# A change to a kernel

A Trainium2 kernel in raw Bass. Each change is traced through the code before it is run; then its result is given, and at the end why.

## The inputs

The reference program's inputs, by name, type and shape:

~~~text
x: float32 [4, 1024, 256]
ctx_768: float32 [4, 77, 192]
mask_BxS2_bk0: bool [4, 77]
g_xattn: float32 [2]
g_ffn: float32 [2]
L0_xattn_ln_x_g: float32 [192]
L0_xattn_ln_x_b: float32 [192]
L0_xattn_ln_l_g: float32 [256]
L0_xattn_ln_l_b: float32 [256]
L0_xattn_qn_g: float32 [64]
L0_xattn_kn_g: float32 [64]
L0_xattn_Wq: float32 [256, 256]
L0_xattn_Wkv: float32 [512, 192]
L0_xattn_Wlkv: float32 [512, 256]
L0_xattn_Wo: float32 [256, 256]
L0_xattn_bo: float32 [256]
L0_ffn_Wr: float32 [256, 64]
L0_ffn_br: float32 [64]
L0_ffn_Wup: float32 [64, 256, 64]
L0_ffn_bup: float32 [64, 64]
L0_ffn_Wgate: float32 [64, 256, 64]
L0_ffn_bgate: float32 [64, 64]
L0_ffn_Wdown: float32 [64, 64, 256]
L0_ffn_bdown: float32 [64, 256]
L1_xattn_Wq: float32 [256, 1024]
L1_xattn_Wk: float32 [192, 1024]
L1_xattn_Wv: float32 [192, 1024]
L1_xattn_Wo: float32 [1024, 256]
L1_xattn_bo: float32 [256]
L1_ffn_clip_x: float32 [1]
L1_ffn_clip_down: float32 [1]
L1_ffn_w_gate: float32 [704, 256]
L1_ffn_w_up: float32 [704, 256]
L1_ffn_w_down: float32 [256, 704]
~~~

## The kernel

This version passes the check below. Parts that the changes do not touch are left out, as marked.

~~~python
from contextlib import ExitStack
import concourse.bass as bass
from concourse import mybir
ALU = mybir.AluOpType
ACT = mybir.ActivationFunctionType
F32 = mybir.dt.float32
F16 = mybir.dt.float16
BF16 = mybir.dt.bfloat16
U32 = mybir.dt.uint32
U8 = mybir.dt.uint8
X = mybir.AxisListType.X
EPS = 1e-5
# ... lines 13 to 18 left out
    def wait_ge(self, name, value):
        if value > self.passed.get(name, 0):
            self.e.wait_ge(self.sems[name], value)
            self.passed[name] = value
# ... lines 23 to 67 left out
def build(nc, I, out):
    ctx = ExitStack()
    with ctx:
        emit(nc, I, out, ctx)
def emit(nc, I, out, ctx):
    S = Counted(nc, ctx)
# ... lines 74 to 79 left out
    xv = I["x"].rearrange("(i p) d -> p i d", p=128)
# ... lines 81 to 83 left out
    def bank(i, n=1):
        return ps[:, i, :] if n == 1 else ps[:, i:i + n, :].rearrange("p b n -> p (b n)")
# ... lines 86 to 90 left out
    L = area(BASE, WORDS)
# ... lines 92 to 102 left out
    KAc, KBc, KM = L.take([4, 4, 77], F16), L.take([4, 4, 77], F16), L.take([4, 77], F16)
# ... lines 104 to 120 left out
    MX, MC = L.take([4, 8]), L.take([4, 8])
    RD = [L.take([4]) for _ in range(2)]
    SETS = []
    for _ in range(2):
        at = L.at
        KQ = [L.take([4, 1024], F16) for _ in range(4)] + [[L.take([8, 4, 65], F16) for _ in range(2)]]
        SETS.insert(0, (at, L.at, KQ))
    assert SETS[0][0] <= WORDS - 8192
    R = area(SETS[0][0], SETS[0][1])
    WL, WC, WO = R.take([2, 768]), R.take([2, 512]), R.take([2, 256])
    U = area(SETS[1][0], SETS[1][1])
    WA, WB, TT = U.take([8, 256]), U.take([2, 1024]), U.take([8, 308])
    cT = U.take([2, 308])
    s0_ = U.at
    SM = [[U.take([4, 308], F16) for _ in range(2)] for _ in range(2)]
    U = area(s0_, SETS[1][1])
    SV = [[U.take([4, 256], F16) for _ in range(2)] for _ in range(2)]
    UF = [area(SETS[1][1] - 308 * (z + 1), SETS[1][1]).take([308]) for z in range(2)]
    assert s0_ + 4 * 616 <= SETS[1][1] - 616
    R = area(q0_, q0_ + 4096)
# ... lines 141 to 145 left out
    T_ = area(TOP, WORDS)
    stg, SC, B1, B2 = T_.take([4096]), T_.take([2048]), T_.take([2048]), T_.take([2048])
    FS_at = T_.at
    SCt, SCt2 = [v.rearrange("p (j h e) -> p j h e", h=2, e=64) for v in (SC, T_.take([2048]))]
# ... lines 150 to 165 left out
    STG = [stg[:, 1024 * i:1024 * i + 1024] for i in range(4)]
# ... lines 167 to 173 left out
    L = area(BASE, TOP)
# ... lines 175 to 180 left out
    PT = [[L.take([10, 128], F16) for _ in range(2)] for _ in range(3)]
# ... lines 182 to 187 left out
    K_ = area(TOP + 5024, WORDS)
    XH = [K_.take([4, 256]) for _ in range(6)] + [Z.take([4, 256]) for _ in range(2)]
    raw = area(TOP + 5024 + 2048, WORDS)
    wg, wu, wd = raw.take([6, 256]), raw.take([6, 256]), raw.take([2, 704])
    L = area(AFTER, TOP)
    WG, WU, WDq = L.take([2, 704], BF16), L.take([2, 704], BF16), L.take([6, 256], BF16)
    sw, s, am, rw = L.take([16]), L.take([24]), L.take([32]), L.take([16])
    H = area(BASE, H_end).take([6, 4096])
    L = area(TOP, TOP + 5024)
    XQ = [L.take([2, 512], BF16) for _ in range(2)]
    FSb = [L.take([512]) for _ in range(2)]
    Y2 = [L.take([4, 256]) for _ in range(2)]
    mg, nmg = L.take([1]), L.take([1])
    SD, dg = L.take([256]), L.take([128])
    hm, sgx = L.take([48]), L.take([12])
    HQ = [area(v, v + 1536).take([6, 512], BF16) for v in HQ_at]
# ... lines 204 to 227 stand in the diff
            n = 72 * b + t
            o += [(n, "SC", b, t), (n + 1.1, "LO", b, t), (n + LAG + 0.9, "GA", b, t)]
        for tg in range(2):
            p = 72 * b + 36 * tg + 35 + LAG + 1
            o += [(p + 1.6, "PA", b, tg, 0), (p + 3.6, "PB", b, tg, 0), (p + 5.6, "PA", b, tg, 1), (p + 7.6, "PB", b, tg, 1)]
        return o
    def routing():
        o = [(0, "RW")]
        for n in range(8):
            p = 216 + (2 + 6.5 * n if n < 6 else 54 if n == 6 else 90)
            o += [(p, "RA", n), (p + 2.5, "RB", n), (p + 4, "RT", n, 0), (p + 4.5, "RT", n, 1), (p + 6, "RC", n), (p + 8, "RD", n)]
        o += [(216 + 32, "SP", 0)]
        ex = [(lv, k) for lv in range(10) for k in range(lv + 1)]
        o += [(216 + 33.5 + 1.5 * n, "SX", 0) + x for n, x in enumerate(ex[:SORT_EARLY])]
        o[0] = (215.5, "RW")
        return [(x[0] + 0.4,) + x[1:] for x in o]
# ... lines 244 to 251 left out
        tg, r = divmod(t, 36)
# ... lines 253 to 255 left out
    for c in range(4):
        for nm, D in (("Wup", UP), ("Wgate", GT)):
            for k in range(2):
                W1JOBS.append((I[nm][128 * k:128 * k + 128, 1024 * c:1024 * c + 1024],
                               D[0][:, k, 1024 * c:1024 * c + 1024], D[1][:, k, 1024 * c:1024 * c + 1024]))
    for c2 in range(8):
        W1JOBS.append((I["Wdown"][512 * c2:512 * c2 + 512, :].rearrange("(c p) d -> p c d", p=128),
# ... lines 263 to 275 left out
    PTL = PT
# ... lines 277 to 306 left out
    for n, (g, c, early) in enumerate(UNITS):
# ... lines 308 to 310 left out
    for src in range(2):
        SIDE += [("round", src, c) for c in (0, 2, 4)]
        SIDE += [("flip", src, k, c0) for k in range(2) for c0 in (0, 4)]
# ... lines 314 to 342 left out
    def tensor(e):
        W = Lane(e, S, "pe_own")
        empty = {b: [] for b in range(8)}
        def claim(*banks):
            for b in banks:
                for name, n in empty[b]:
# ... lines 349 to 358 left out
        for k in range(2):
            mm(bank(0)[:, 0:512], rep(lb[:, k:k + 1], [128, 128]), WL[:, k, 0:512], k == 0, k == 1)
            m = mm(bank(1)[:, 0:256], rep(lb[:, k:k + 1], [128, 128]), WL[:, k, 512:768], k == 0, k == 1)
        m.then_inc(S["first"], 1)
        empty[0] = empty[1] = [("bias", 1)]
        W.wait_ge("const", 5)
        def C0():
# ... lines 366 to 369 left out
            empty[6] = [("bias", 2)]
        def C2():
# ... lines 372 to 376 left out
            empty[4], empty[5] = [("cact", 1), ("ctl", 1)], [("cact", 2), ("ctl", 2)]
        def C3(b):
            bk = 6 + b % 2
            claim(bk)
            W.wait_ge("cact", 2)
            W.wait_ge("ctl", 2)
            W.wait_ge("wsplit", 2)
            for k, n in ((0, 128), (1, 64)):
                m = mm3(bank(bk)[0:77, :], (CTh[0:n, k, b, :], CTl[0:n, k, b, :]), (WCh[0:n, k, :], WCl[0:n, k, :]),
                        k == 0, k == 1)
            m.then_inc(S["first"], 1)
            empty[bk] = [("ckv", 2 * b + 2)]
        def C5(b):
            bk = 4 + b % 2
            claim(bk)
            W.wait_ge("kcn", b + 1)
            for h in range(4):
                m = tp(bank(bk)[:, 77 * h:77 * h + 77], KC[0:77, b, h, :], ident[0:77, 0:77])
            m.then_inc(S["first"], 1)
            empty[bk] = [("cact", 6 + b + 1), ("ctl", 2 + b + 1)]
# ... lines 397 to 403 stand in the diff
            empty[bk] = [("t1e", 8 * ph + c + 1)]
        def PU(i):
            if i < 32:
                h = 4 * (i // 4 % 4) + i % 4
# ... lines 408 to 425 stand in the diff
                W.wait_ge("xn", 4 * n + t + 1)
                m = tp(bank(bk)[:, 128 * t:128 * t + 128], src[:, t, 128 * k:128 * k + 128], ident)
            m.then_inc(S["xT"], 1)
            empty[bk] = [("xTh", 2 * n + k + 1), ("xTl", 2 * n + k + 1)]
        def TU(b, tg, k):
            turned(xh, k, k, 2 * b + tg)
        def PJ(b, tg, t):
            g = 2 * b + tg
            bk = 2 * (t % 2)
            claim(bk, bk + 1)
            W.wait_ge("xTh", 2 * g + 2)
            W.wait_ge("xTl", 2 * g + 2)
            W.wait_ge("wsplit", 1)
            for k in range(2):
                L_ = (XTh[:, k, 128 * t:128 * t + 128], XTl[:, k, 128 * t:128 * t + 128])
                mm3(bank(bk), L_, (WLh[:, k, 0:512], WLl[:, k, 0:512]), k == 0, k == 1)
                m = mm3(bank(bk + 1)[:, 0:256], L_, (WLh[:, k, 512:768], WLl[:, k, 512:768]), k == 0, k == 1)
            m.then_inc(S["pj"], 1)
            empty[bk] = empty[bk + 1] = [("qkv", 2 * (4 * g + t + 1))]
        def TR(b, tg, k):
# ... lines 446 to 452 left out
            m.then_inc(S["tr"], 1)
            empty[bk] = [("qa" if w else "ka", 4 * g + h + 1), ("ql" if w else "kb", 4 * g + h + 1)]
        def MXT_(b, h, j):
            KA, KB, QA, QB, V = SETS[b % 2][2]
# ... lines 457 to 461 left out
            if j == 2:
                W.wait_ge("km", 4 * b + h + 1)
                for i in range(8):
                    m = mm(bank(bk + i // 4)[:, 77 * (i % 4):77 * (i % 4) + 77], QA[0:64, h, 128 * i:128 * i + 128],
                           KM[0:64, h, :], True, True)
# ... lines 467 to 471 left out
            empty[bk] = empty[bk + 1] = [("mxr", m_ + 1)]
        def QBT(b, h):
# ... lines 474 to 480 left out
            empty[bk] = [("qm", 4 * b + h + 1)]
        def SCO(b, t):
            n = 72 * b + t
            _, tg, h, c = steps(n)
            KA, KB, QA, QB, V = SETS[b % 2][2]
# ... lines 486 to 496 left out
            mm(bank(bk)[0:nk_], lb_, QB[0:65, h, q0:q0 + 512], False, True).then_inc(S["sc"], 1)
            empty[bk] = [("p", n + 1)]
        def GA(b, t_):
            n = 72 * b + t_
            _, tg, h, c = steps(n)
            V = SETS[b % 2][2][4]
            sl, bk = n % 8, 6 + h % 2
            nk_ = 128 if c < 8 else 77
            v = [x[:, c, h, :] for x in V] if c < 8 else [VCh[0:77, b, h, :], VCl[0:77, b, h, :]]
            if c == 0:
                claim(bk)
                W.wait_ge("vh", 8 * b + 8)
# ... lines 509 to 522 left out
            empty[bk] = [("o", 8 * b + 4 * tg + h + 1)]
        def PA(b, tg, j):
# ... lines 525 to 531 left out
            empty[7] = [("oth", 2 * g + j + 1), ("otl", 2 * g + j + 1)]
        def PB(b, tg, j):
# ... lines 534 to 540 left out
            empty[7] = [("x1", 4 * g + 2 * j + 1)]
        def RT(g, k):
            turned(xh, k, k, 8 + g)
        def RC(g):
# ... lines 545 to 554 left out
            empty[2 + z] = [("rls", 2 * g + 1)]
        def SPT(p):
            for q in range(2):
# ... lines 558 to 562 left out
                empty[q] = [("fb", 2 * p + q + 1)]
        do = {"C0": C0, "C2": C2, "C3": C3, "C5": C5, "PT": PT, "PU": PU, "PV": PV, "TU": TU, "PJ": PJ, "TR": TR, "MX": MXT_,
              "QB": QBT, "SC": SCO, "GA": GA, "PA": PA, "PB": PB, "RT": RT, "RC": RC, "SP": SPT}
        for x in ORDER:
            if x[0] in do:
                do[x[0]](*x[1:])
# ... lines 569 to 577 left out
        def early(n, gate):
# ... lines 579 to 582 left out
            if gate:
                wide(GT, n, g, c, 6 + n % 2, "gt")
                empty[6 + n % 2] = [("gev", n + 1)]
            else:
                wide(UP, n, g, c, 4 + n % 2, "up")
                empty[4 + n % 2] = [("sil", n + 1)]
        def count(s_):
            T_ = 2 if s_ == 0 else 8
# ... lines 591 to 593 left out
        def rank_equal():
# ... lines 595 to 600 left out
            empty[2] = [("routed", 4)]
# ... lines 602 to 606 left out
        def shares(q):
# ... lines 608 to 613 left out
            empty[q % 2] = [("fD", q + 1)]
        def share(q):
            W.wait_ge("fD", q + 1)
            for h in range(2):
# ... lines 618 to 622 left out
                empty[bk] = [("fsc", 2 * q + h + 1), ("fl", 2 * q + h + 1)]
        SPT(1)
        for q in range(4):
# ... lines 626 to 631 left out
            empty[bk] = [("sS", q + 1)]
# ... lines 633 to 648 left out
        def widen(w, turned_before):
# ... lines 650 to 657 left out
            empty[w % 2] = [("sil", w + 1)]
        def narrow(n):
# ... lines 660 to 677 left out
            if c == 31:
                empty[b0], empty[b0 + 1] = [("my", DONE[g] + 1)], [("my", DONE[g] + 2)]
        just_turned, wide_last = False, EARLY - 1
        for x in EXPERTS:
            if x[0] == "widen":
                n, wide_last = x[1:]
                widen(wide_last, just_turned)
                empty[2 + wide_last % 2] = [("hf", 2 * n + 1)]
# ... lines 686 to 691 left out
        def sim(i):
# ... lines 693 to 697 left out
            for n, (n0, n1) in enumerate(SL):
# ... lines 699 to 702 left out
                empty[n] = [("sf", 3 * i + n + 1)]
            m.then_inc(S["sim"], 1)
        def gather1(j):
            b, T_ = j // 8, PTL[j % 3]
            claim(6)
            W.wait_ge("ph", 3 * j + 3)
# ... lines 709 to 714 left out
            empty[6] = [("y1", j + 1)]
        def flip(j):
            W.wait_ge("pn", j + 1)
            for n, c0 in enumerate((0, 4, 8)):
                claim(3 + n)
                for c in range(c0, min(c0 + 4, 10)):
                    r_ = 128 if c < 9 else 80
                    m = tp(bank(3 + n)[0:r_, 128 * (c - c0):128 * (c - c0) + 128], LP[j % 3][:, 128 * c:128 * c + r_], ident)
                m.then_inc(S["pf"], 1)
                empty[3 + n] = [("ph", 3 * j + n + 1), ("pl", 3 * j + n + 1)]
        def side(x):
            if x[0] == "flip":
                src, k, c0 = x[1:]
                claim(7)
                W.wait_ge("wq", 6 * src + 6)
                for c in range(c0, 4 if c0 == 0 else 6):
                    r_ = 128 if c < 5 else 64
                    m = tp(bank(7)[:, 128 * (c - c0):128 * (c - c0) + r_], (wg, wu)[src][0:r_, c, 128 * k:128 * k + 128],
                           ident[0:r_, 0:r_])
                m.then_inc(S["wt"], 1)
                empty[7] = [("wc", 4 * src + 2 * k + c0 // 4 + 1)]
            elif x[0] == "flipd":
# ... lines 737 to 744 left out
                empty[7] = [("wc", 9 + x[1] // 2)]
# ... lines 746 to 756 left out
        def whole_max(n):
# ... lines 758 to 762 left out
            empty[7] = [("wmd", 3 * n + 3)]
        def whole(g):
            W.wait_ge("xq", g + 1)
            for k in range(2):
# ... lines 767 to 770 left out
                empty[6 + k] = [("xqe", 2 * g + k + 1)]
# ... lines 772 to 774 left out
        for n in range(48):
# ... lines 776 to 783 left out
            empty[n % 3], empty[3 + n % 3] = [("fsl", n + 1)], [("fh", n + 1)]
# ... lines 785 to 791 left out
        for g in range(8):
# ... lines 793 to 802 left out
            empty[b0] = empty[b0 + 1] = [("y2", g + 1)]
    def vector(e):
        W = Lane(e, S, "dve_own")
        def tt(o, a, b, op):
            return e.tensor_tensor(o, a, b, op)
# ... lines 808 to 828 left out
        def normed(dst, g, done="xn"):
            for i in range(4 * g, 4 * g + 4):
                ts(dst[:, i % 4, :], xs[:, i, :], mv[:, i, 0:1], rst[:, i:i + 1], ALU.subtract,
                   ALU.mult).then_inc(S[done], 1)
        def turned_lo(XTh_, XTl_, k, bk, n):
            W.wait_ge("xTh", 2 * n + k + 1)
            tt(XTl_[:, k, :], bank(bk), XTh_[:, k, :], ALU.subtract).then_inc(S["xTl"], 1)
        def WLT():
# ... lines 837 to 839 left out
            for k in range(2):
                m = ts(WL[:, k, :], WL[:, k, :], lg[:, k:k + 1], None, ALU.mult)
            W.after(W.own(m))
            for k in range(2):
                m = cp(WLh[:, k, :], WL[:, k, :])
            W.after(W.own(m))
            for k in range(2):
                m = tt(WLl[:, k, :], WL[:, k, :], WLh[:, k, :], ALU.subtract)
            m.then_inc(S["wsplit"], 1)
        def C0():
# ... lines 850 to 862 left out
            ts(mc[0:77], mc[0:77], 1.0, 1e30, ALU.subtract, ALU.mult)
# ... lines 864 to 866 left out
        def C1():
# ... lines 868 to 870 left out
            for b in range(4):
                ts(cx[0:77, b, :], cx[0:77, b, :], cmv[0:77, b, 0:1], crs[0:77, b:b + 1], ALU.subtract,
                   ALU.mult).then_inc(S["cxn"], 1)
            for k in range(2):
# ... lines 875 to 880 left out
                tt(WOl[:, k, :], WO[:, k, :], WOh[:, k, :], ALU.subtract)
                m = tt(WCl[0:n, k, :], WC[0:n, k, :], WCh[0:n, k, :], ALU.subtract)
# ... lines 883 to 886 left out
        def C2():
            for k, bk, n in ((0, 4, 128), (1, 5, 64)):
                h, l = CTh[0:n, k].rearrange("p b j -> p (b j)"), CTl[0:n, k].rearrange("p b j -> p (b j)")
                W.wait_ge("cact", k + 1)
                tt(l, bank(bk)[0:n, 0:308], h, ALU.subtract).then_inc(S["ctl"], 1)
        def C3(b):
# ... lines 893 to 900 left out
        def square(b):
            W.wait_ge("cact", 2 + b + 1)
            red(css[0:77, b, :], csq[0:77], ALU.add).then_inc(S["css"], 1)
        def C4():
            square(3)
            W.wait_ge("ckv", 8)
            a = W.own(cp(VCh[0:77, :, :, 0:64], VC[0:77]))
            W.wait_ge("css", 5)
            ts(css[0:77], css[0:77], 1.0 / 64, 1e-16, ALU.mult, ALU.max).then_inc(S["css"], 1)
            W.after(a)
            tt(VCl[0:77, :, :, 0:64], VC[0:77], VCh[0:77, :, :, 0:64], ALU.subtract)
            W.wait_ge("const", 7)
            for b in range(4):
                tt(KC[0:77, b].rearrange("p h (u d) -> p h u d", u=2), rep(KR[0:77, b].unsqueeze(2), [77, 4, 2, 64]),
                   rep(css[0:77, b, :].unsqueeze(2).unsqueeze(3), [77, 4, 2, 64]), ALU.mult).then_inc(S["kcn"], 1)
        def C5(b):
# ... lines 917 to 922 stand in the diff
            stats(g, folded=True)
        def NO(b, tg):
            g = 2 * b + tg
            W.wait_ge("rstd", g + 1)
            W.wait_ge("xT", 2 * g)
            normed(xh, g)
        def TU(b, tg, k):
            turned_lo(XTh, XTl, k, k, 2 * b + tg)
        def EV(b, tg, t):
            n = 8 * b + 4 * tg + t + 1
            bk = 2 * (t % 2)
            W.wait_ge("pj", n)
            W.wait_ge("nk", 2 * (2 * b + tg))
            tt(QK[:, t].rearrange("p w d -> p (w d)"), bank(bk), bL[:, 0:512], ALU.add).then_inc(S["qkv"], 1)
            W.wait_ge("vl", n - 2)
            tt(V32[t % 2].rearrange("p h d -> p (h d)"), bank(bk + 1)[:, 0:256], bL[:, 512:768], ALU.add).then_inc(S["qkv"], 1)
            if t:
                squares(b, tg, t - 1)
        def squares(b, tg, t):
            W.wait_ge("sq", 8 * b + 4 * tg + t + 1)
            red(SS[tg][:, t, :], SQ, ALU.add).then_inc(S["ss"], 1)
        def RN(b, tg):
            squares(b, tg, 3)
            W.wait_ge("ss", 8 * b + 4 * tg + 4)
            ts(SS[tg], SS[tg], 1.0 / 64, 1e-16, ALU.mult, ALU.max).then_inc(S["ssv"], 1)
            if tg == 0 and b < 2:
# ... lines 949 to 956 stand in the diff
                e.memset(V[0][:, :, :, 64], 1.0)
                e.memset(V[1][:, :, :, 64], 0.0)
        def NR(b, tg):
            W.wait_ge("rn", 2 * b + tg + 1)
            for w in (1, 0):
                W.wait_ge("tr", 8 * (2 * b + tg) - 4 * w)
                tt(ND[:, :, 4 * w:4 * w + 4, 0:64], QK[:, :, 4 * w:4 * w + 4, :], rep(SS[tg][:, :, 4 * w:4 * w + 4].unsqueeze(3), [128, 4, 4, 64]), ALU.mult).then_inc(S["nk"], 1)
        def TR(b, tg, k):
            KA, KB, QA, QB, V = SETS[b % 2][2]
            w, h = divmod(k, 4)
            n, bk, c0 = 8 * b + 4 * tg + h + 1, k % 4, 512 * tg
            if w == 0:
                W.wait_ge("ka", n)
                tt(KB[0:64, h, c0:c0 + 512], bank(bk)[0:64], KA[0:64, h, c0:c0 + 512], ALU.subtract).then_inc(S["kb"], 1)
            else:
                W.wait_ge("qa", n)
                stt(QA[64:128, h, c0:c0 + 512], bank(bk)[64:128], g2[64:128], QA[64:128, h, c0:c0 + 512], ALU.mult,
                    ALU.subtract).then_inc(S["ql"], 1)
        def KMT(b, h):
            KA, KB, QA, QB, V = SETS[b % 2][2]
            W.wait_ge("mx", 36 * (b - 1) + 9 * h + 3)
            W.wait_ge("cact", 10)
            W.after(W.own(tt(KM[0:64, h, :], KAc[0:64, b, h, :], mb[0:64, 77 * b:77 * b + 77], ALU.mult)))
            W.wait_ge("ka", 8 * b + h + 1)
            stt(KM[0:64, h, :], mn[0:64, 77 * b:77 * b + 77], KA[0:64, h, 0:1], KM[0:64, h, :], ALU.mult,
                ALU.add).then_inc(S["km"], 1)
            W.wait_ge("qa", 8 * b + 5 + h)
            cp(QB[0:64, h, :], QA[0:64, h, :]).then_inc(S["qc"], 1)
        def MXT_(b, h, j):
# ... lines 986 to 992 left out
            else:
                red(MX[:, h, j - (j > 2):j - (j > 2) + 1], v, ALU.max).then_inc(S["mxr"], 1)
        def NEG(b, h):
            W.wait_ge("mxr", 36 * b + 9 * h + 9)
            W.after(W.own(tt(MX[:, h, :], MX[:, h, :], MC[:, h, :], ALU.max)))
            ts(MN[:, h, :], MX[:, h, :], -1.0, None, ALU.mult).then_inc(S["mn"], 1)
        def GA(b, t):
# ... lines 1000 to 1006 left out
            W.after(W.own(e.reciprocal(RD[h % 2], acc[:, :, 64])))
            W.wait_ge("py", 4 * g - 1)
            tt(O[:, :, 64 * h:64 * h + 64], acc[:, :, 0:64], rep(RD[h % 2].unsqueeze(2), [128, 4, 64]),
               ALU.mult).then_inc(S["o"], 1)
        def PA(b, tg, j):
            g = 2 * b + tg
            W.wait_ge("oth", 2 * g + j + 1)
            tt(OTl, bank(7).rearrange("p (t n) -> p t n", t=4), OTh, ALU.subtract).then_inc(S["otl"], 1)
# ... lines 1015 to 1022 left out
        def RW():
            W.wait_ge("w1", 48)
            W.after(W.own(cp(WR[0], wr)))
            tt(WR[1], wr, WR[0], ALU.subtract).then_inc(S["wrs"], 1)
        def RA(g):
# ... lines 1028 to 1035 left out
        def RC(g):
# ... lines 1037 to 1042 left out
            tt(lgt[z], lgt[z], rep(rsm[z][:, 0:4].unsqueeze(2), [128, 4, 64]), ALU.subtract).then_inc(S["rls"], 1)
        def RD_(g):
# ... lines 1045 to 1053 left out
            if done:
                m.then_inc(S[done], 1)
            else:
                W.after(W.own(m))
        def spread(c0, c1, k, src, dst, done=None):
            sv, dv = [v[:, c0:c1].rearrange("p (n a k) -> p n a k", a=2, k=k) for v in (src, dst)]
            exchange(sv[:, :, 0, :], sv[:, :, 1, :], dv[:, :, 0, :], dv[:, :, 1, :], done)
        def mirror(c0, c1, k, src, dst):
            sv, dv = [v[:, c0:c1].rearrange("p (n w) -> p n w", w=2 * k) for v in (src, dst)]
            exchange(sv[:, :, 0:k], sv[:, :, k:2 * k][:, :, ::-1], dv[:, :, 0:k], dv[:, :, k:2 * k])
        def SX(p, lv, k):
            n = lv * (lv + 1) // 2 + k
            src, dst = (B1, B2) if n % 2 == 0 else (B2, B1)
            if n == 0:
                W.wait_ge("fb", 2 * p + 2)
            if k == 0:
# ... lines 1070 to 1076 stand in the diff
            if x[0] in do:
                do[x[0]](*x[1:])
        W.wait_ge("rsc", 8)
        W.wait_ge("w1", 112)
        W.after(W.own(cp(BD[0], bd)))
        tt(BD[1], bd, BD[0], ALU.subtract)
        W.after(W.own(cp(dup[:, 0:64], ident[:, 0:64])))
        a = W.own(tt(dup[:, 0:64], dup[:, 0:64], ident[:, 64:128], ALU.add))
        b_ = W.own(e.memset(low, 0.0))
        W.after(a)
        cp(dup[:, 64:128], dup[:, 0:64])
        W.after(b_)
        cp(low[:, 64:128], ident[:, 0:64])
        def group_norm(g):
            W.wait_ge("xT", 2 * (16 + g))
            normed(mxh, g % 8)
# ... lines 1093 to 1100 left out
        for n, (lv, k) in enumerate([(lv, k) for lv in range(10) for k in range(lv + 1)]):
# ... lines 1102 to 1139 left out
        for s_ in range(11):
            T_ = 2 if s_ == 0 else 8
# ... lines 1142 to 1156 left out
        W.after(W.own(tt(cum, cum, tot, ALU.subtract)))
# ... lines 1158 to 1172 left out
        ts(GTB, SC, TH[:, 0:1], None, ALU.is_gt).then_inc(S["routed"], 1)
        W.after(W.own(ts(EQ, SC, TH[:, 0:1], None, ALU.is_equal)))
        e.tensor_tensor_scan(CS, rep(ones[:, 0:1], [128, 2048]), EQ, 0.0, ALU.mult, ALU.add).then_inc(S["routed"], 1)
        W.wait_ge("cnt", 13)
        W.after(W.own(tt(msm[:, 2:3], TH[:, 1:2], bank(0)[:, 0:1], ALU.subtract)))
        W.after(W.own(tt(msm[:, 3:4], msm[:, 2:3], bank(1)[:, 0:1], ALU.subtract)))
        W.after(W.own(stt(EQ, CS, msm[:, 3:4], EQ, ALU.is_le, ALU.mult)))
        W.after(W.own(tt(EQ, EQ, GTB, ALU.add)))
        tt(EQ, EQ, SC, ALU.mult).then_inc(S["routed"], 1)
        def share_lo(n):
            q, h = divmod(n, 2)
            c0 = 2048 * h + 512 * q
            W.wait_ge("fsc", n + 1)
            tt(FS[64:128, c0:c0 + 512], bank(2 + n % 2)[64:128], FS[64:128, c0:c0 + 512], ALU.subtract).then_inc(S["fl"], 1)
# ... lines 1187 to 1205 left out
        def low_half(n):
            W.wait_ge("hh", n + 1)
            tt(Hl[n % 3], HQ4[n % 4], Hh[n % 3], ALU.subtract).then_inc(S["hl"], 1)
# ... lines 1209 to 1250 left out
        def side(x):
# ... lines 1252 to 1262 left out
            elif x[0] == "round":
# ... lines 1264 to 1270 left out
                for r_, v in at:
                    ts(v, v, MAGIC, 127.0, ALU.subtract, ALU.min).then_inc(S["wq"], 1)
        for x in ATTEND:
# ... lines 1274 to 1312 left out
            elif x[0] == "rest":
                j = x[1]
                for n, (r_, u0, c0, c1) in enumerate(((128, 0, 0, 4), (128, 0, 4, 8), (128, 0, 8, 9), (80, 1, 9, 10))):
                    bk = min(n, 2)
                    W.wait_ge("ph", 3 * j + bk + 1)
                    m = tt(PT[j % 3][1][0:r_, c0:c1, :],
                           bank(3 + bk)[0:r_, 128 * u0:128 * (u0 + c1 - c0)].rearrange("p (c t) -> p c t", t=128),
                           PT[j % 3][0][0:r_, c0:c1, :], ALU.subtract)
# ... lines 1321 to 1381 left out
        for g in range(8):
# ... lines 1383 to 1386 left out
            ts(HQ[g % 2][0:64, 5, :], H[0:64, 5, 512 * g:512 * g + 512], MAGIC, None, ALU.subtract).then_inc(S["qhb"], 1)
# ... lines 1388 to 1390 left out
    def scalar(e):
        W = Lane(e, S, "act_own")
        def fn(o, i, f, bias=0.0, scale=1.0):
            return e.activation(o, i, f, bias=bias, scale=scale)
        def turned_hi(XTh_, k, bk, n):
            W.wait_ge("xT", 2 * n + k + 1)
            e.copy(XTh_[:, k, :], bank(bk)).then_inc(S["xTh"], 1)
        def load(name, dst, src):
            e.dma_start(dst, src).then_inc(S[name], 16)
        load("gate", gat[:, 0:2], I["g_xattn"].partition_broadcast(128))
        load("gate", gat[:, 2:4], I["g_ffn"].partition_broadcast(128))
        load("wB", cx[0:77], I["ctx"].rearrange("b j c -> j b c"))
        for k in range(2):
            n = 128 - 64 * k
            load("wB", WC[0:n, k, :], I["WkvT"][128 * k:128 * k + n, :])
            load("wB", cb[0:n, k:k + 1], I["ln_x_b"][128 * k:128 * k + n].unsqueeze(1))
            load("wB", cg[0:n, k:k + 1], I["ln_x_g"][128 * k:128 * k + n].unsqueeze(1))
        W.wait_ge("gate", 32)
        fn(gat[:, 4:8], gat[:, 0:4], ACT.Tanh).then_inc(S["gates"], 1)
        def C2():
            W.wait_ge("first", 3)
            for k, bk, n in ((0, 4, 128), (1, 5, 64)):
                e.copy(CTh[0:n, k].rearrange("p b j -> p (b j)"), bank(bk)[0:n, 0:308]).then_inc(S["cact"], 1)
        def C3(b):
            W.wait_ge("ckv", 2 * b + 1)
            W.wait_ge("css", 1 + b)
            fn(csq[0:77], KR[0:77, b], ACT.Square).then_inc(S["cact"], 1)
        def C5(b):
            W.wait_ge("first", 7 + b + 1)
            e.copy(KAc[:, b], bank(4 + b % 2)[:, 0:308].rearrange("p (h j) -> p h j", h=4)).then_inc(S["cact"], 1)
        def PT(ph, c):
            W.wait_ge("t1", 8 * ph + c + 1)
            e.activation(TT[:, c, :], bank(4 + c % 4)[:, 0:308], ACT.Copy, scale=1.0 if ph else 0.125).then_inc(S["t1e"], 1)
        def PU(i):
            u = i - 1
            if not 0 <= u < 32:
                return
# ... lines 1428 to 1436 stand in the diff
                return
            z = u // 4 % 2
            W.wait_ge("u", 33 + u)
# ... lines 1440 to 1460 stand in the diff
        def NR(b, tg):
            for w in range(2):
                W.wait_ge("nk", 2 * (2 * b + tg) + w + 1)
                v = ND[:, :, 4 - 4 * w:8 - 4 * w, :]
                e.copy(v[:, :, :, 64:128], v[:, :, :, 0:64]).then_inc(S["nk2"], 1)
        def TR(b, tg, k):
            KA, KB, QA, QB, V = SETS[b % 2][2]
            w, h = divmod(k, 4)
            n, bk, c0 = 8 * (2 * b + tg) + k + 1, k % 4, 512 * tg
            W.wait_ge("tr", n)
            if w == 0:
                e.copy(KA[:, h, c0:c0 + 512], bank(bk)).then_inc(S["ka"], 1)
            else:
                e.activation(QA[:, h, c0:c0 + 512], bank(bk), ACT.Copy, scale=g2).then_inc(S["qa"], 1)
        def QBT(b, h):
            QB = SETS[b % 2][2][3]
            W.wait_ge("mt", 4 * b + h + 1)
            e.copy(QB[64:65, h, :], bank(1 + 2 * (h % 2)).bitcast(F16)[64:65, :]).then_inc(S["qm"], 1)
        def SCO(b, t):
# ... lines 1480 to 1484 left out
                W.wait_ge("ctl", 6)
            W.wait_ge("ga", n - 7)
            W.wait_ge("sc", n + 1)
            fn(PH[n % 8][0:nk_], o, ACT.Exp, bias=bias)
            W.wait_ge("lo", n - 4)
            fn(P[n % 5][0:nk_], o, ACT.Exp, bias=bias).then_inc(S["p"], 1)
        def PA(b, tg, j):
            W.wait_ge("py", 4 * (2 * b + tg) + 2 * j + 1)
            e.copy(OTh, bank(7).rearrange("p (t n) -> p t n", t=4)).then_inc(S["oth"], 1)
        def RT(g, k):
            turned_hi(RXT[g % 2][0], k, k, 8 + g)
        def RC(g):
            W.wait_ge("rls", 2 * g + 2)
            fn(ex[g % 2], lgt[g % 2], ACT.Exp).then_inc(S["rex"], 1)
        def SPT(p):
# ... lines 1500 to 1506 stand in the diff
                do[x[0]](*x[1:])
        SPT(1)
        for q in range(4):
            W.wait_ge("sT", q + 1)
            e.copy(SC[:, 512 * q:512 * q + 512], bank(4 + q)).then_inc(S["sS"], 1)
        def weight(n):
            src, hi, lo = W1JOBS[n]
            z = (n + 1) % 4
            st = STG[z] if len(src.shape) == 2 else STG[z].rearrange("p (c d) -> p c d", c=4)
            W.wait_ge("g%d" % z, 16 * (n // 4 + 1))
            e.copy(hi, st).then_inc(S["wh"], 1)
        def group_turn(g, k, bk):
            turned_hi(MXT[g % 2][0], k, bk, 16 + g)
        def keep(n):
            W.wait_ge("gev", n + 1)
# ... lines 1522 to 1533 left out
        def share(q):
            for n in (2 * q, 2 * q + 1):
                h = n % 2
                c0 = 2048 * h + 512 * q
                W.wait_ge("fd", n + 1)
                e.copy(FS[:, c0:c0 + 512], bank(2 + n % 2))
                e.copy(FR[64 * h:64 * h + 64, 512 * q:512 * q + 512], bank(2 + n % 2)[64 * h:64 * h + 64]).then_inc(S["fsc"], 1)
# ... lines 1541 to 1557 left out
        def high_half(n):
            W.wait_ge("nar", n - 2)
            W.wait_ge("hf", 2 * n + 2)
            e.copy(Hh[n % 3], HQ4[n % 4]).then_inc(S["hh"], 1)
# ... lines 1562 to 1576 left out
        def side(x):
# ... lines 1578 to 1580 left out
            elif x[0] == "flip":
                src, k, c0 = x[1:]
                n = 4 * src + 2 * k + c0 // 4 + 1
                wdt = 512 if c0 == 0 else 192
                W.wait_ge("wt", n)
                e.copy((WG, WU)[src][:, k, 128 * c0:128 * c0 + wdt], bank(7)[:, 0:wdt]).then_inc(S["wc"], 1)
            elif x[0] == "flipd":
                c, src2 = x[1], bank(7).rearrange("p (u n) -> p u n", u=2)
                W.wait_ge("wt", 9 + c // 2)
                if c < 4:
                    e.copy(WDq[:, c:c + 2, :], src2).then_inc(S["wc"], 1)
                else:
                    e.copy(WDq[:, c, :], src2[:, 0, :])
                    e.copy(WDq[0:64, c + 1, :], src2[0:64, 1, :]).then_inc(S["wc"], 1)
        for x in ATTEND:
# ... lines 1596 to 1605 left out
            elif x[0] == "flip":
                j = x[1]
                W.wait_ge("av", j - 2)
                for n, (r_, u0, c0, c1) in enumerate(((128, 0, 0, 4), (128, 0, 4, 8), (128, 0, 8, 9), (80, 1, 9, 10))):
                    bk = min(n, 2)
                    W.wait_ge("pf", 3 * j + bk + 1)
                    m = e.copy(PTL[j % 3][0][0:r_, c0:c1, :],
                               bank(3 + bk)[0:r_, 128 * u0:128 * (u0 + c1 - c0)].rearrange("p (c t) -> p c t", t=128))
                    if n != 2:
                        m.then_inc(S["ph"], 1)
# ... lines 1616 to 1647 left out
    def gpsimd(e):
        W = Lane(e, S, "pool_own")
        def power(o, n, done):
            e.tensor_tensor(o, o, half[0:o.shape[0], 0:n], ALU.pow).then_inc(S[done], 1)
        e.memset(ident, 1.0).then_inc(S["const"], 1)
        W.wait_ge("const", 1)
        e.affine_select(out=ident, in_=ident, compare_op=ALU.is_equal, fill=0.0, base=0, pattern=[[-1, 128]],
                        channel_multiplier=1).then_inc(S["const"], 1)
        e.memset(ones, 1.0).then_inc(S["const"], 1)
        e.memset(zero, 0.0).then_inc(S["const"], 1)
        e.memset(half, -0.5).then_inc(S["const"], 1)
        W.wait_ge("const", 5)
        def C0():
            W.wait_ge("css", 1)
            power(crs[0:77], 4, "const")
        def C4():
            W.wait_ge("css", 6)
# ... lines 1665 to 1689 stand in the diff
            e.tensor_tensor(V[1][:, i, :, 0:64], V32[t % 2], V[0][:, i, :, 0:64], ALU.subtract).then_inc(S["vl"], 1)
        def RN(b, tg):
            W.wait_ge("ssv", 2 * b + tg + 1)
            power(SS[tg].rearrange("p i h -> p (i h)"), 32, "rn")
        def LO(b, t):
            n = 72 * b + t
            nk_ = 128 if steps(n)[3] < 8 else 77
            W.wait_ge("p", n + 1)
            e.tensor_tensor(PL[n % 8][0:nk_], P[n % 5][0:nk_], PH[n % 8][0:nk_], ALU.subtract).then_inc(S["lo"], 1)
        def RA(g):
            W.wait_ge("var", 8 + g + 1)
            power(rst[:, 4 * g:4 * g + 4], 4, "rstd")
        def RD_(g):
# ... lines 1703 to 1709 stand in the diff
        W.wait_ge("rsc", 8)
        W.after(W.own(e.memset(up64[0:64], 1.0)))
        e.affine_select(out=up64[0:64], in_=up64[0:64], compare_op=ALU.is_gt, fill=0.0, base=0, pattern=[[1, 64]],
                        channel_multiplier=-1).then_inc(S["const"], 1)
        e.iota(io[0:64], [[1, 64]], base=0, channel_multiplier=0, allow_small_or_imprecise_dtypes=True).then_inc(S["const"], 1)
        for n, (src, hi, lo) in enumerate(W1JOBS):
            z = (n + 1) % 4
            st = STG[z] if len(src.shape) == 2 else STG[z].rearrange("p (c d) -> p c d", c=4)
            W.wait_ge("wh", n + 1)
            e.tensor_tensor(lo, st, hi, ALU.subtract).then_inc(S["wl"], 1)
        def rstd(g, n, var, done):
            W.wait_ge(var, n + 1)
            power(rst[:, 4 * g:4 * g + 4], 4, done)
        rstd(0, 16, "var", "rstd")
        for x in ATTEND:
            if x[0] == "side" and x[1] == ("begin", 0):
# ... lines 1726 to 1749 left out
    def sync(e):
        W = Lane(e, S, "sp_own")
        def load(name, dst, src):
            e.dma_start(dst, src).then_inc(S[name], 16)
        load("wA", WL[:, :, 0:256], I["WqT"].rearrange("(k p) n -> p k n", p=128))
        load("wA", WL[:, :, 256:768], I["WlkvT"].rearrange("(k p) n -> p k n", p=128))
        for k in range(2):
            load("wA", lg[:, k:k + 1], I["ln_l_g"][128 * k:128 * k + 128].unsqueeze(1))
            load("wA", lb[:, k:k + 1], I["ln_l_b"][128 * k:128 * k + 128].unsqueeze(1))
        load("xin0", xs[:, 0:8, :], xv[:, 0:8, :])
        load("wB", WO, I["WoT"].rearrange("(k p) n -> p k n", p=128))
        load("wB", boB, I["bo0"].partition_broadcast(128))
        load("wB", mu, I["mask"].rearrange("b j -> (b j)").partition_broadcast(128))
        for b in range(4):
            load("wB", mcu[0:77, b:b + 1], I["mask"][b].unsqueeze(1))
        for k in range(2):
            load("wB", g2[64 * k:64 * k + 64, :], I["qn_g"].unsqueeze(1))
            load("wB", kg[64 * k:64 * k + 64, :], I["kn_g"].unsqueeze(1))
        for k, n in ((0, 128), (1, 64)):
# ... lines 1769 to 1790 stand in the diff
        for k in range(2):
            load("w1", wr[:, k, :], I["Wr"][128 * k:128 * k + 128, :])
        load("w1", brB, I["br"].partition_broadcast(128))
        W.wait_ge("rsc", 8)
        W.wait_ge("rsc2", 8)
        for k in range(2):
            load("w1", bd[64 * k:64 * k + 64, :], I["bdown"])
        load("w1", bup, I["bup"])
        load("w1", bgt, I["bgate"])
        for n, (src, hi, lo) in enumerate(W1JOBS):
            z = (n + 1) % 4
            st = STG[z] if len(src.shape) == 2 else STG[z].rearrange("p (c d) -> p c d", c=4)
            W.wait_ge("wl", n - 3)
            load("g%d" % z, st, src)
        W.wait_ge("routed", 1)
        load("swap", B2[0:64], B1[64:128])
# ... lines 1807 to 1830 left out
        for n, (g, c, _) in enumerate(UNITS):
# ... lines 1832 to 1844 left out
        load("w2", bo1B, I["bo1"].partition_broadcast(128))
        for dst, nm in ((wg, "wgate"), (wu, "wup")):
            load("w2", dst[:, 0:5, :], I[nm][0:640, :].rearrange("(c p) d -> p c d", p=128))
            load("w2", dst[0:64, 5, :], I[nm][640:704, :])
        load("w2", wd, I["wdown"].rearrange("(k p) i -> p k i", p=128))
        load("w2", s[:, 0:1], I["clip_x"].partition_broadcast(128))
        load("w2", s[:, 1:2], I["clip_down"].partition_broadcast(128))
# ... lines 1852 to 1876 left out
def kernel(**inputs):
# ... lines 1878 to 1905 left out
    arrays, I = {}, {}
    for k, a in A.items():
        arrays["in_" + k] = a
        I[k] = nc.dram_tensor("in_" + k, a.shape, mybir.dt.from_np(a.dtype), kind="ExternalInput").ap()
    o = nc.dram_tensor("out", (4096, 256), F32, kind="ExternalOutput").ap()
    build(nc, I, o)
    r = run_bass_kernel_spmd(nc, [arrays], core_ids=[0])
    return r.results[0]["out"].reshape(4, 1024, 256)
~~~

## The check

Each version is built for the chip and then run in the instruction-level simulator with its race detector on. The run must end, and the outputs must be finite and agree with the reference within bounds. A version can fail by a data race, a semaphore race, a deadlock, NaN or inf, wrong values, a read of memory that it has not written, or a refusal by the build. The simulator fills memory that was never written with NaN and refuses most reads of bytes that still belong to an earlier tile.

## Change 1, to the kernel above

~~~diff
--- before.py
+++ after.py
@@ -204,24 +204,25 @@
     LAG = 7
     def front(b):
         o = []
-        for tg, (st, no, tu, pj, rn, nr, tr) in enumerate(((0, 2, 3.5, 6.5, 12.3, 16, 19), (5, 8, 10.9, 17, 22.8, 27, 30))):
-            o += [(st, "ST", b, tg), (no, "NO", b, tg), (tu, "TU", b, tg, 0), (tu + 0.5, "TU", b, tg, 1)]
+        for tg, (st, no, tu, pj, vh, rn, nr, tr) in enumerate(((-4, -2, 0, (4, 6, 9, 11), (8.2, 8.5, 10.5, 12.5), 13.5, 17.5, 20.5),
+                                                              (0, 3, 12, (28, 30, 32, 34), (29.5, 31.5, 33.5, 35.5), 36.5, 40.5, 43.5))):
+            o += [(st, "ST", b, tg), (no, "NO", b, tg), (tu, "TU", b, tg, 0), (tu + 1, "TU", b, tg, 1)]
             for t in range(4):
-                o += [(pj + 1.3 * t, "PJ", b, tg, t), (pj + 1.3 * t + 1, "EV", b, tg, t)]
+                o += [(pj[t], "PJ", b, tg, t), (pj[t] + 1.2, "EV", b, tg, t), (vh[t], "VH", b, tg, t)]
             o += [(rn, "RN", b, tg), (nr, "NR", b, tg)]
-            o += [(tr + 0.6 * k, "TR", b, tg, k) for k in range(8)]
+            o += [(tr + 0.9 * k, "TR", b, tg, k) for k in range(8)]
         for h in range(4):
-            p = 35 + 11 * h
-            o += [(p - 2, "KM", b, h)] + [(p + 1.1 * m, "MX", b, h, m) for m in range(9)]
-            o += [(p + 10.3, "NEG", b, h), (p + 12.5, "QB", b, h)]
+            p = 52 + 9.5 * h
+            o += [(p - 2, "KM", b, h)] + [(p + 1.05 * m, "MX", b, h, m) for m in range(9)]
+            o += [(p + 10.2, "NEG", b, h), (p + 12.5, "QB", b, h)]
         return [(72 * (b - 1) + x[0] + 0.2,) + x[1:] for x in o]
     def setup():
         o = [(0.2, "WL"), (1, "C0"), (4.1, "C1"), (6, "C2")] + [(9 + 2 * b, "C3", b) for b in range(4)]
         o += [(18, "C4")] + [(20 + b, "C5", b) for b in range(4)]
         u = [("PT", 0, c) for c in range(8)] + [("PU", i) for i in range(34)]
         u += [("PT", 1, c) for c in range(8)] + [("PV", i) for i in range(66)]
-        o += [(8 + 63 * n / len(u),) + x for n, x in enumerate(u)]
-        return [(x[0] - 72 + 0.3,) + x[1:] for x in o]
+        o += [(12 + 64 * n / len(u),) + x for n, x in enumerate(u)]
+        return [(x[0] - 77 + 0.3,) + x[1:] for x in o]
     def back(b):
         o = []
         for t in range(72):
@@ -397,7 +398,7 @@
         def PT(ph, c):
             bk = 4 + c % 4
             claim(bk)
-            W.wait_ge("pw", 32 + 48 * ph + 48)
+            W.wait_ge("pw", 64 + 48 * ph)
             for k, n in ((0, 128), (1, 64)):
                 m = mm(bank(bk)[:, 0:308], WB[0:n, k, 128 * c:128 * c + 128], cT[0:n, k, :], k == 0, k == 1)
             m.then_inc(S["t1"], 1)
@@ -408,18 +409,20 @@
                 o, c, dk, bk = 64 * (h % 2), h // 2, i // 16, 4 + i % 4
                 claim(bk)
                 W.wait_ge("t1e", 8)
+                W.wait_ge("pw", 80)
                 m = mm(bank(bk)[:, 0:308], WA[o:o + 64, c, 128 * dk:128 * dk + 128], TT[o:o + 64, c, :], True, True)
                 m.then_inc(S["u"], 1)
-                empty[bk] = [("uh", i + 1)]
+                empty[bk] = [("ul", i // 2 + 1)] if i % 2 == 0 else [("uh", i + 1)]
         def PV(i):
             if i < 64:
                 h = 4 * (i // 4 % 4) + i % 4
                 o, c, b, bk = 64 * (h % 2), h // 2, i // 16, 4 + i % 4
                 claim(bk)
                 W.wait_ge("t1e", 16)
+                W.wait_ge("pw", 128)
                 m = mm(bank(bk)[0:77, 0:256], TT[o:o + 64, c, 77 * b:77 * b + 77], WA[o:o + 64, c, :], True, True)
                 m.then_inc(S["u"], 1)
-                empty[bk] = [("uh", 33 + i)]
+                empty[bk] = [("ul", 16 + i // 2 + 1)] if i % 2 == 0 else [("uh", 33 + i)]
         def turned(src, k, bk, n):
             claim(bk)
             for t in range(4):
@@ -917,6 +920,22 @@
             W.wait_ge("cact", 6 + b + 1)
             tt(KBc[0:64, b], bank(4 + b % 2)[:, 0:308].rearrange("p (h j) -> p h j", h=4)[0:64], KAc[0:64, b],
                ALU.subtract).then_inc(S["ctl"], 1)
+        def PU(i):
+            u = i - 1
+            if not 0 <= u < 32 or u % 2:
+                return
+            z, c0 = u // 4 % 2, 77 * (u % 4)
+            W.wait_ge("uh", u + 1)
+            tt(SM[z][1][:, :, c0:c0 + 77], bank(4 + u % 4)[:, 0:308].rearrange("p (b j) -> p b j", b=4),
+               SM[z][0][:, :, c0:c0 + 77], ALU.subtract).then_inc(S["ul"], 1)
+        def PV(i):
+            u = i - 1
+            if not 0 <= u < 64 or u % 2:
+                return
+            z = u // 4 % 2
+            W.wait_ge("uh", 33 + u)
+            tt(SV[z][1][0:77, u % 4, :], bank(4 + u % 4)[0:77, 0:256], SV[z][0][0:77, u % 4, :],
+               ALU.subtract).then_inc(S["ul"], 1)
         def ST(b, tg):
             g = 2 * b + tg
             W.wait_ge("xin%d" % b, 16)
@@ -949,8 +968,7 @@
                 KA, KB, QA, QB, V = SETS[b][2]
                 W.wait_ge("wsplit", 2)
                 if b == 1:
-                    W.wait_ge("u", 96)
-                    W.wait_ge("ul", 96)
+                    W.wait_ge("ulp", 48)
                     W.wait_ge("st0", 384)
                     W.wait_ge("st1", 384)
                 e.memset(KB[64:65], 1.0)
@@ -1070,7 +1088,7 @@
                 mirror(1024 * p, 1024 * p + 1024, 1 << lv, src, dst)
             else:
                 spread(1024 * p, 1024 * p + 1024, 1 << (lv - k), src, dst)
-        do = {"WL": WLT, "C0": C0, "C1": C1, "C2": C2, "C3": C3, "C4": C4, "C5": C5, "ST": ST, "NO": NO, "TU": TU, "EV": EV,
+        do = {"WL": WLT, "C0": C0, "C1": C1, "C2": C2, "C3": C3, "C4": C4, "C5": C5, "PU": PU, "PV": PV, "ST": ST, "NO": NO, "TU": TU, "EV": EV,
               "RN": RN, "NR": NR, "TR": TR, "KM": KMT, "MX": MXT_, "NEG": NEG, "GA": GA, "PA": PA, "PB": PB, "RW": RW, "RA": RA,
               "RB": RB, "RT": RT, "RC": RC, "RD": RD_, "SX": SX}
         for x in ORDER:
@@ -1428,9 +1446,11 @@
             z, c0 = u // 4 % 2, 77 * (u % 4)
             W.wait_ge("u", u + 1)
             W.wait_ge("st%d" % z, 32 * (u // 8))
-            e.copy(SM[z][0][:, :, c0:c0 + 77], bank(4 + u % 4)[:, 0:308].rearrange("p (b j) -> p b j", b=4))
-            W.wait_ge("ul", u - 1)
-            e.copy(UF[u % 2], bank(4 + u % 4)[:, 0:308]).then_inc(S["uh"], 1)
+            m = e.copy(SM[z][0][:, :, c0:c0 + 77], bank(4 + u % 4)[:, 0:308].rearrange("p (b j) -> p b j", b=4))
+            if u % 2:
+                W.wait_ge("ulp", u // 2 - 1)
+                m = e.copy(UF[u // 2 % 2], bank(4 + u % 4)[:, 0:308])
+            m.then_inc(S["uh"], 1)
         def PV(i):
             u = i - 1
             if not 0 <= u < 64:
@@ -1440,21 +1460,26 @@
             if u == 0:
                 W.wait_ge("st1", 128)
             W.wait_ge("st%d" % z, 128 + 32 * (u // 8))
-            e.copy(SV[z][0][0:77, u % 4, :], bank(4 + u % 4)[0:77, 0:256])
-            W.wait_ge("ul", 31 + u)
-            e.copy(UF[u % 2][0:77, 0:256], bank(4 + u % 4)[0:77, 0:256]).then_inc(S["uh"], 1)
+            m = e.copy(SV[z][0][0:77, u % 4, :], bank(4 + u % 4)[0:77, 0:256])
+            if u % 2:
+                W.wait_ge("ulp", 16 + u // 2 - 1)
+                m = e.copy(UF[u // 2 % 2][0:77, 0:256], bank(4 + u % 4)[0:77, 0:256])
+            m.then_inc(S["uh"], 1)
         def TU(b, tg, k):
             turned_hi(XTh, k, k, 2 * b + tg)
         def EV(b, tg, t):
-            V = SETS[b % 2][2][4]
-            i, n = 4 * tg + t, 8 * b + 4 * tg + t + 1
+            n = 8 * b + 4 * tg + t + 1
             W.wait_ge("qkv", 2 * n - 1)
             W.wait_ge("ss", n - 1)
             fn(SQ, QK[:, t], ACT.Square).then_inc(S["sq"], 1)
+        def VH(b, tg, t):
+            V = SETS[b % 2][2][4]
+            i, n = 4 * tg + t, 8 * b + 4 * tg + t + 1
             W.wait_ge("qkv", 2 * n)
             W.wait_ge("ga", 72 * (b - 1))
             if b == 1 and i == 0:
-                W.wait_ge("ul", 96)
+                W.wait_ge("ul", 48)
+                W.wait_ge("ulp", 48)
                 W.wait_ge("st0", 384)
                 W.wait_ge("st1", 384)
             e.copy(V[0][:, i, :, 0:64], V32[t % 2]).then_inc(S["vh"], 1)
@@ -1500,7 +1525,7 @@
             for q in range(2):
                 W.wait_ge("fp", 2 * p + q + 1)
                 e.copy(B1[:, 128 * (8 * p + 4 * q):128 * (8 * p + 4 * q) + 512], bank(q)).then_inc(S["fb"], 1)
-        do = {"C2": C2, "C3": C3, "C5": C5, "PT": PT, "PU": PU, "PV": PV, "TU": TU, "EV": EV, "NR": NR, "TR": TR, "QB": QBT, "SC": SCO,
+        do = {"C2": C2, "C3": C3, "C5": C5, "PT": PT, "PU": PU, "PV": PV, "TU": TU, "EV": EV, "VH": VH, "NR": NR, "TR": TR, "QB": QBT, "SC": SCO,
               "PA": PA, "RT": RT, "RC": RC, "SP": SPT}
         for x in ORDER:
             if x[0] in do:
@@ -1665,25 +1690,25 @@
             power(css[0:77].rearrange("p b h -> p (b h)"), 16, "const")
         def PU(i):
             u = i - 2
-            if not 0 <= u < 32:
+            if not 0 <= u < 32 or u % 2 == 0:
                 return
             z, c0 = u // 4 % 2, 77 * (u % 4)
             W.wait_ge("uh", u + 1)
-            e.tensor_tensor(SM[z][1][:, :, c0:c0 + 77], UF[u % 2].rearrange("p (b j) -> p b j", b=4),
-                            SM[z][0][:, :, c0:c0 + 77], ALU.subtract).then_inc(S["ul"], 1)
+            e.tensor_tensor(SM[z][1][:, :, c0:c0 + 77], UF[u // 2 % 2].rearrange("p (b j) -> p b j", b=4),
+                            SM[z][0][:, :, c0:c0 + 77], ALU.subtract).then_inc(S["ulp"], 1)
         def PV(i):
             u = i - 2
-            if not 0 <= u < 64:
+            if not 0 <= u < 64 or u % 2 == 0:
                 return
             z = u // 4 % 2
             W.wait_ge("uh", 33 + u)
-            e.tensor_tensor(SV[z][1][0:77, u % 4, :], UF[u % 2][0:77, 0:256], SV[z][0][0:77, u % 4, :],
-                            ALU.subtract).then_inc(S["ul"], 1)
+            e.tensor_tensor(SV[z][1][0:77, u % 4, :], UF[u // 2 % 2][0:77, 0:256], SV[z][0][0:77, u % 4, :],
+                            ALU.subtract).then_inc(S["ulp"], 1)
         def ST(b, tg):
             g = 2 * b + tg
             W.wait_ge("var", g + 1)
             power(rst[:, 4 * g:4 * g + 4], 4, "rstd")
-        def EV(b, tg, t):
+        def VH(b, tg, t):
             V = SETS[b % 2][2][4]
             i, n = 4 * tg + t, 8 * b + 4 * tg + t + 1
             W.wait_ge("vh", n)
@@ -1703,7 +1728,7 @@
             j, h = sorted_at(g)
             W.wait_ge("rsc", g + 1)
             e.tensor_copy(SCt2[:, 4 * (g % 4):4 * (g % 4) + 4, g // 4, :], SCt[:, j:j + 4, h, :]).then_inc(S["rsc2"], 1)
-        do = {"C0": C0, "C4": C4, "PU": PU, "PV": PV, "ST": ST, "EV": EV, "RN": RN, "LO": LO, "RA": RA, "RD": RD_}
+        do = {"C0": C0, "C4": C4, "PU": PU, "PV": PV, "ST": ST, "VH": VH, "RN": RN, "LO": LO, "RA": RA, "RD": RD_}
         for x in ORDER:
             if x[0] in do:
                 do[x[0]](*x[1:])
@@ -1769,22 +1794,26 @@
             load("pw", cT[0:n, k, :], I["ctxT"][128 * k:128 * k + n, :])
         for ph, (na, nb) in enumerate((("Wq1T", "Wk1"), ("Wo1", "Wv1"))):
             if ph:
+                W.wait_ge("t1", 8)
+            for k, n in ((0, 128), (1, 64)):
+                load("pw", WB[0:n, k, :], I[nb][128 * k:128 * k + n, :])
+            if ph:
                 W.wait_ge("u", 32)
             load("pw", WA, I[na].rearrange("(c p) d -> p c d", p=128))
-            for k, n in ((0, 128), (1, 64)):
-                load("pw", WB[0:n, k, :], I[nb][128 * k:128 * k + n, :])
             if ph == 0:
                 for b in range(1, 4):
                     load("xin%d" % b, xs[:, 8 * b:8 * b + 8, :], xv[:, 8 * b:8 * b + 8, :])
                 for j in range(8):
                     z, dk, hh = j % 2, j // 4, j % 4
-                    W.wait_ge("ul", 4 * j + 4)
+                    W.wait_ge("ul", 2 * j + 2)
+                    W.wait_ge("ulp", 2 * j + 2)
                     for n in range(2):
                         load("st%d" % z, MQD[n, dk, :, :, 308 * hh:308 * hh + 308], SM[z][n])
             else:
                 for j in range(16):
                     z, b, q = j % 2, j // 4, j % 4
-                    W.wait_ge("ul", 32 + 4 * j + 4)
+                    W.wait_ge("ul", 16 + 2 * j + 2)
+                    W.wait_ge("ulp", 16 + 2 * j + 2)
                     for n in range(2):
                         load("st%d" % z, VWD[n, b, 308 * q:308 * q + 308, :].rearrange("(h j) d -> j h d", j=77), SV[z][n][0:77])
         W.wait_ge("tr", 64)
~~~

### Trace

1. Hunks, in order.
- `front`/`setup`: new positions in ORDER; item "VH" split from "EV"; setup shifted from -72 to -77.
- PE `PT`: wait on "pw" becomes `64 + 48 * ph` (64, 112), formerly 80, 128. PE `PU`/`PV`: new waits "pw" 80 and 128; `empty[bk]` for banks 4..7 names "ul" for even i.
- DVE: new `PU`/`PV`, even u, read PSUM banks 4 and 6, write `SM[z][1]`/`SV[z][1]`, increment "ul". `RN` at b == 1 waits "ulp" 48 in place of "u"/"ul" 96. `do` gains both names.
- ACT: UF written only for odd u; `EV` split into `EV` and `VH`.
- Pool: odd u only, UF index `u // 2 % 2`, increments "ulp"; `EV` renamed `VH`.
- Sync: the WB loads go before the WA load; a wait on "t1" 8 in phase 1; stores wait on "ul" and "ulp".

2. UF slots. ACT at odd u runs `W.wait_ge("ulp", u // 2 - 1)` and writes `UF[u // 2 % 2]`. With m = u // 2, the former user of the slot is m - 2, whose Pool read brings "ulp" to m - 1. For u = 1, 3 the wait is trivial; u = 5 (m = 2) waits for 1; u = 31 waits for 14. In PV, u = 1 waits for 15, and slot 0 was last read by m = 14, count 15. u = 63 waits for 46. The slots are safe.

3. "uh" counts. Even u: `m` is the SM copy and carries the increment. Odd u: `m` is rebound to the UF copy. One increment per u gives 32 in PU and 96 after PV. For odd u the SM copy has no increment of its own; the Trainium skill's PSUM page calls the ScalarE queue strict FIFO, and Pool reads both after the later copy's increment. This rests on that FIFO.

4. Banks 4..7. Even i: `empty[bk] = [("ul", i // 2 + 1)]`; DVE for u = 0 increments "ul" to 1, for u = 30 to 16, for PV u = 0 to 17 = 16 + 0 + 1. DVE waits "uh" u + 1 first, so the ACT read of that bank precedes the DVE read, and PE claims after the DVE read. Odd i: "uh" i + 1, after both ACT reads. The last PV: u = 62 gives "ul" 48. Is the DVE operand legal? It has one PSUM input, fp32, and SBUF fp16 for the other input and the output; that is allowed on VectorE.

5. Stores. Batch j holds u = 4j..4j+3: two even, two odd. `"ul", 2 * j + 2` and `"ulp", 2 * j + 2` give 2 and 2 at j = 0, 16 and 16 at j = 7. Phase 1: 16 + 2j + 2, so 48 at j = 15. ACT's "st" gate of 32 * (u // 8) is unchanged, and DVE and Pool follow ACT through "uh". At b == 1 `RN` waits "ulp" 48 (after "uh" 96, hence after PE's "u" 96) and both "st" at 384; DMA stores waited on "ul" 48. Dropping "u" loses no order.

6. VH placing: can an engine's order cycle? For tg 0, EV is at 5.2, 7.2, 10.2, 12.2 and VH at 8.2, 8.5, 10.5, 12.5. EV t = 2 waits "vl" n - 2, that is VH 0 at 8.2; EV t = 3 needs VH 1 at 8.5. For tg 1, EV at 29.2 needs VH 2 of tg 0 at 10.5. VH waits "ga" 72(b - 1); the last such GA sits at 72(b-1) - 1 + 7.9 = +6.9, before VH at +8.4. No cycle there. XTh: TU of tg 1 (12) follows PJ t = 3 (11) on PE, so its "xT" increment follows those reads, given in-order matmul completion.

7. MX and QB. QB h = 3 is at 52 + 28.5 + 12.5 + 0.2 = 93.2 from 72(b-1), that is 72b + 21.2; SCO reads head 3 from t = 27 at 9 steps a head. Head 1: 74.2 against 81. KM h = 0 at 50 follows TR k = 7 at 43.5 + 6.3 = 49.8. The order holds; most MX bank lines are left out.

8. "pw" in phase 0. Sync issues cT (two loads, 32), then WB (two loads, to 64), then, with `if ph:` false, immediately `load("pw", WA, ...)`, to 80. Nothing on SP stands between the WB loads and the WA load, and all five increment "pw". PE then runs `W.wait_ge("pw", 64 + 48 * ph)`, that is 64, and reads `WB[0:n, k, ...]` and cT. Does 64 identify cT and WB? Four of five loads make 64: cT, one WB half and WA make 64 as well, and so do partial counts of all five.

9. Does issue order on the SP queue rescue this? The Trainium skill's DMA page says completion is not FIFO per issuing engine, that two DMAs in flight sharing one semaphore can let a wait pass before the earlier has landed, and that an intermediate value does not tell which bytes have. WB's second load covers 64 partitions and WA 128, over up to 16 engines that finish independently. So the wait of 64 can be met by WA's increments. The earlier value 80 was the full total of everything issued until then, since the next "pw" loads came only after "u" 32; that wait had one meaning.

10. Phase 1. Sync first finishes the eight store batches, whose last waits "ulp" 16, so "uh" and "u" are at 32 already. Then "t1" 8 is met, the WB loads go out, "u" 32 is met, and WA goes out at once. PE waits 112 = 80 + 32 with 48 in flight: WA plus one WB half reaches it. The same ambiguity returns. The overwrite of WB itself is ordered by "t1" 8.

11. PU's and PV's later waits of 80 and 128 are full totals; they come after PT's reads and do not protect them. Other printed shared loads wait on totals ("gate" 32, "w1" 48 and 112) or have a semaphore per slot ("g%d", "st%d"). The lines that create semaphores, "ulp" included, are left out.

12. Weighing. The PSUM, UF, store and VH changes close. What remains is "pw": partial waits of 64 and 112 while WA increments the same semaphore unordered. It exists on every schedule, and the earliest is PT of phase 0 during setup. The resulting unprotected read of WB is the same fault seen as data; the first form is a wait that different increments can meet. The forecast is a semaphore race on "pw"; the remaining doubt is whether the detector grants order to loads of one queue.

Verdict before the run: it fails with a semaphore race (chance of passing: 21 in 100).

### Result

The version failed with a semaphore race.

~~~text
SemaphoreRace: PE (I-1264) waits for semaphore $103 pw >= 64, which can be met by SP (I-70) (incremented it to 16), SP (I-71) (incremented it to 32), SP (I-72) (incremented it to 48), SP (I-73) (incremented it to 64) and also by SP (I-71) (incremented it to 32), SP (I-72) (incremented it to 48), SP (I-73) (incremented it to 64), SP (I-74) (incremented it to 80): on hardware the wait may pass after either.
~~~

## Trying a fix

Step 8 found this. The wait is PE's `64 + 48 * ph` at ph = 0. SP I-70 to I-73 are likely the cT and WB loads, and I-74 the WA load, which lifts "pw" to 80. Step 10's 112 is the same slip. WA needs its own semaphore.

~~~diff
--- before.py
+++ after.py
@@ -399,5 +399,5 @@
             bk = 4 + c % 4
             claim(bk)
-            W.wait_ge("pw", 64 + 48 * ph)
+            W.wait_ge("pw", 64 + 32 * ph)
             for k, n in ((0, 128), (1, 64)):
                 m = mm(bank(bk)[:, 0:308], WB[0:n, k, 128 * c:128 * c + 128], cT[0:n, k, :], k == 0, k == 1)
@@ -410,5 +410,5 @@
                 claim(bk)
                 W.wait_ge("t1e", 8)
-                W.wait_ge("pw", 80)
+                W.wait_ge("pwa", 16)
                 m = mm(bank(bk)[:, 0:308], WA[o:o + 64, c, 128 * dk:128 * dk + 128], TT[o:o + 64, c, :], True, True)
                 m.then_inc(S["u"], 1)
@@ -420,5 +420,5 @@
                 claim(bk)
                 W.wait_ge("t1e", 16)
-                W.wait_ge("pw", 128)
+                W.wait_ge("pwa", 32)
                 m = mm(bank(bk)[0:77, 0:256], TT[o:o + 64, c, 77 * b:77 * b + 77], WA[o:o + 64, c, :], True, True)
                 m.then_inc(S["u"], 1)
@@ -1800,5 +1800,5 @@
             if ph:
                 W.wait_ge("u", 32)
-            load("pw", WA, I[na].rearrange("(c p) d -> p c d", p=128))
+            load("pwa", WA, I[na].rearrange("(c p) d -> p c d", p=128))
             if ph == 0:
                 for b in range(1, 4):
~~~

"pw" now totals 64 and 96, and "pwa" 16 and 32, each wait being a full total. The next "pw" loads follow "t1" 8 and the next WA load follows "u" 32, so both are ordered after the earlier waits. The name "pwa" should be created on use, as "ulp" likely was. A left-out wait on "pw" above 96 would deadlock, and the new ORDER positions may hide a second fault. Passing is more likely than not. Chance of passing: 69 in 100.

The patched version deadlocked.

~~~text
DeadlockException: Deadlock detected!
simulate(): machine quiescent with 43 timeline(s) still parked — deadlock:
  core 0 I-180: parked on SemWait { wait: SyncWait { sync_type: semaphore, id: 114, ant_name: Some("tr"), wait_mode: sem_ge_imm, wait_value: Some(64), wait_reg: None }, receive_overhead_ns: 0 }
  core 0 I-1914: parked on DeviceAcquire { device: Engine { engine: PE, component: WAIT_STAGE }, role: OTHER, parts: DeviceParts { mask: 65535, mode: 0 } }
  core 0 I-1914: parked on SemWait { wait: SyncWait { sync_type: semaphore, id: 160, ant_name: Some("qkv"), wait_mode: sem_ge_imm, wait_value: Some(20), wait_reg: None }, receive_overhead_ns: 29 }
  core 0 I-1915: parked on DeviceAcquire { device: Engine { engine: PE, component: WAIT_STAGE }, role: OTHER, parts: DeviceParts { mask: 65535, mode: 0 } }
[cut]
~~~

### A second try, on top of the first

The first fault is gone; one that it hid now shows. PE I-1914 waits for "qkv" 20, which is 2 * (4g + t + 1) at g = 2, t = 1: PJ(1, 0, 1) filled banks 2 and 3. That PJ stands at 6.2 and its EV, with 1.2, at 7.4. MX(0, 2, 7) stands between, at 52 + 19 + 7.35 + 0.2 - 72 = 6.55. By the parity of 9h + j it likely claims the same banks, so PE waits for EV while DVE waits in MX for PE. The new pj and MX positions brought this about. MX(0, 3, 1) at 9.75 likely blocks PJ t = 2 (9.2, EV 10.4) the same way. I-180 waits for "tr" 64 as a consequence. EV must precede every later claim by an item that DVE also serves, so it goes directly behind PJ for all t.

~~~diff
--- before.py
+++ after.py
@@ -209,5 +209,5 @@
             o += [(st, "ST", b, tg), (no, "NO", b, tg), (tu, "TU", b, tg, 0), (tu + 1, "TU", b, tg, 1)]
             for t in range(4):
-                o += [(pj[t], "PJ", b, tg, t), (pj[t] + 1.2, "EV", b, tg, t), (vh[t], "VH", b, tg, t)]
+                o += [(pj[t], "PJ", b, tg, t), (pj[t] + 0.1, "EV", b, tg, t), (vh[t], "VH", b, tg, t)]
             o += [(rn, "RN", b, tg), (nr, "NR", b, tg)]
             o += [(tr + 0.9 * k, "TR", b, tg, k) for k in range(8)]
~~~

No MX, TR, TU or QB position falls between a PJ and its EV now: the nearest MX stands at 4.45, 6.55, 9.75 and 11.85, after EV at 4.3, 6.3, 9.3 and 11.3. "vl" n - 2 still comes from earlier VH items, at 8.4 and 8.7 for t = 2 and 3, and VH still follows EV. Left-out MX and routing lines may hold a further order or buffer conflict, but the printed waits all point backwards in ORDER, so passing is likely. Chance of passing: 75 in 100.

The patched version passed the check.

The patched version passed; it was not run on a chip. The two patches cure both faults: WA counts on "pwa", and each EV stands directly behind its PJ. The bank reading of MX was a guess at left-out lines that the pass fits. Given up is the 1.2 gap in which DVE and ACT had other items. Moving it for t = 0 and 3 and for tg = 1 is likely more than needed; other MX or `pj` positions are another place.

## Why change 1 failed

The rule for the first fault is on the Trainium skill's DMA page: a wait below the total of all DMAs in flight on one semaphore does not say which have landed, and one issuing queue does not order completions. Before the change the loads shared "pw" too, but PT waited for full totals, 80 and 128. A chip could be harmed: by that page, PT may read cT or WB before they have landed (not run).

The second fault has another rule. Each engine takes its items in ORDER, so the item that empties a bank must stand before any item that claims the bank again, wherever the emptying engine also serves the claiming item. Otherwise PE waits for DVE at the claim while DVE waits for PE in the same item. Before the change the last MX of a batch stood at 35 + 33 + 8.8 + 0.2 - 72 = 5.0, ahead of the next batch's first PJ at 6.7, so the EV gap of 1 held no MX.

The trace in hindsight. Steps 8 and 9 decided the first fault: five loads on "pw", a wait of 64, and no completion order on the SP queue. Step 10's count for phase 1 also holds: 80 + 32 = 112 with 48 in flight, total 128. The message does not reach it, and the patched version has neither ambiguity. The doubt left in step 12, whether the detector credits one queue's order, is settled for these loads' increments of "pw": it does not.

The forecast missed the deadlock. Step 6 asked whether an engine's order can cycle and followed EV, VH and "ga", but not the claims on banks 0 to 3 by the previous batch's MX. Step 7 checked QB against SCO and KM against TR alone and left most MX bank lines open. So step 12's "What remains is "pw"" was false.

The UF, "ul", "ulp" and VH lines stand unchanged in the patched version, which passed the simulator. Step 3 rested on the ScalarE FIFO.

To carry over. When a change lowers a wait on a DMA semaphore so that work can start before a later load, check that the new value is the full total of all loads then in flight on that semaphore; otherwise the later load can stand in for an earlier one. When a change also moves items in a shared order, check for each bank that no claim of it by an item which the emptying engine also serves now stands between the item that fills it and the item that empties it.
